# A change to a kernel

A Trainium2 kernel in raw Bass for eight cores. Each change is traced through the code before it is run; then its result is given, and at the end why.

## The inputs

The reference program's inputs, by name, type and shape, before any split over the cores:

~~~text
x: float32 [32, 256, 256]
cond_1024: float32 [32, 256]
L0_cond_router_w: float32 [8, 256]
L0_cond_router_t_w: float32 [8, 256]
L0_cond_router_bias: float32 [8]
L0_cond_sw1: float32 [512, 256]
L0_cond_sw3: float32 [512, 256]
L0_cond_sw2: float32 [256, 512]
L0_cond_rw1: float32 [8, 128, 256]
L0_cond_rw2: float32 [8, 256, 128]
L1_cond_Wx: float32 [256, 256]
L1_cond_Wh: float32 [256, 256]
L1_cond_b: float32 [256]
~~~

## The kernel

This version passes the check below. Parts that the changes do not touch are left out, as marked.

~~~python
# ... lines 1 to 3 stand in the diff
F32 = mybir.dt.float32
F32R = mybir.dt.float32r
F16 = mybir.dt.float16
ALU = mybir.AluOpType
ACT = mybir.ActivationFunctionType
AX = mybir.AxisListType
P = 128
CORES = 8
BATCH, TIME, DIM = 32, 256, 256
SEQS = BATCH // CORES
EXPERTS = 8
HIDDEN_SHARED = 512
KT = DIM // P
STEPS = 64
CHUNKS = TIME // STEPS
TOK = STEPS * SEQS
SHARED = HIDDEN_SHARED // P
BLOCKS = SHARED + EXPERTS
TILES = 2 * SHARED + EXPERTS
EPS = 1e-9
Z_SCALE = 2.0 ** 8
COND = 0
RW = COND + KT * SEQS
RT = RW + KT * EXPERTS
RB = RT + KT * EXPERTS
RANK = RB + EXPERTS
EYE = RANK + EXPERTS
WH = EYE + P
# ... lines 32 to 40 stand in the diff
UNIT_COLS = KT * P
UNIT_MMS = 6
CHUNK_MMS = len(UNITS) * UNIT_MMS
LOADS = [u.split() for u in ("T0", "T1", "T2 T3", "T4 T5", "T6 T7", "T8 T9", "D0 D1", "T10 T11", "D2 D3", "T12 T13",
                             "T14 T15", "D4 D5", "D6 D7", "D8 D9", "D10 D11")]
# ... lines 46 to 49 left out
for _piece in LOADS:
    _ends.append(_ends[-1] + len(_piece) * UNIT_COLS)
PIECES = list(zip(_ends, _ends[1:])) + [(WX, W_COLS)]
X_AFTER = (5, 7, 11)
def place(unit):
    return PLACES.index(unit) * UNIT_COLS
FIRST_SPLITS = [(place(f"T{i}"), place(f"T{i}") + 2 * UNIT_COLS) for i in (4, 6, 8, 10, 12, 14, 0, 2)]
LATER_SPLITS = ([(place(f"D{b}"), place(f"D{b}") + UNIT_COLS) for b in range(BLOCKS)]
                + [(WX + k * DIM, WX + (k + 1) * DIM) for k in range(KT)])
# ... lines 59 to 64 stand in the diff
TURN_STEP = 1
LOW_ROW = 32
BIAS_MMS = KT
INPUT_MMS = BIAS_MMS * 3 * KT
INPUT_LAG = 3
AHEAD, BEHIND = 2, 4
WARM_UPS = 9
def plan():
    blocks = [[], [-2] * AHEAD + [-1] * BEHIND] + [[] for _ in range(2, CHUNKS)]
    inputs = [[] for _ in range(CHUNKS)]
# ... lines 75 to 81 stand in the diff
                inputs[n] += [t] * INPUT_RATE
                free -= INPUT_RATE
        for _ in range(free):
            if len(blocks[c]) == CHUNK_MMS and c + 1 < CHUNKS:
                c += 1
            (blocks[c] if len(blocks[c]) < CHUNK_MMS else idle).append(t)
    assert all(inputs[n][-1] <= n * STEPS - 3 for n in range(1, CHUNKS))
    return blocks, inputs, idle
RATE, INPUT_RATE = 3, 2
MORE_STEPS = 8
BLOCK_STEPS, INPUT_STEPS, IDLE_STEPS = plan()
def work_tables(c):
    pe, act, dve = {}, {}, {}
    tile_step = {}
    for mm, t in enumerate(BLOCK_STEPS[c]):
        unit, n = UNITS[mm // UNIT_MMS], mm % UNIT_MMS
        pe.setdefault(t, []).append((unit[0], int(unit[1:]), n))
        if unit[0] == "T" and n == UNIT_MMS - 1:
            tile_step[int(unit[1:])] = t
    made = []
    for b in range(BLOCKS):
# ... lines 103 to 114 stand in the diff
        act.setdefault(split, []).append(("high", b))
        dve.setdefault(split + 1, []).append(("low", b))
    last = BLOCK_STEPS[c][-1]
    for k in range(KT):
        dve.setdefault(last + 1 + k, []).append(("residual", k))
        act.setdefault(last + 2 + k, []).append(("high_x1", k))
        dve.setdefault(last + 3 + k, []).append(("low_x1", k))
    for n, t in enumerate(INPUT_STEPS[c]):
        pe.setdefault(t, []).append(("I", n, 0))
# ... lines 124 to 130 stand in the diff
    t = 0
    for what, by in wants:
        while (any(t in ACT_WORK[c] for c in range(CHUNKS)) or any(t + 1 in DVE_WORK[c] for c in range(CHUNKS))
               or (t + 1) % GROUP == ADD_SLOT):
            t += 1
        assert t + 2 <= by, (what, t, by)
# ... lines 137 to 166 stand in the diff
            return ctx.enter_context(nc.sbuf_tensor(name, shape, dt))
        def pb(name, shape):
            return ctx.enter_context(nc.psum_tensor(name, shape, F32))
        def sem(name):
            return ctx.enter_context(nc.semaphore(name))
        probe = sb("probe", [P, 1])
        w_raw = sb("w_raw", [P, W_COLS])
        w_hi = sb("w_hi", [P, W_COLS], F32R)
        w_lo = sb("w_lo", [P, W_COLS], F32R)
        small = sb("small", [P, S_COLS])
        x = sb("x", [P, CHUNKS, KT, TOK])
        x_hi = sb("x_hi", [P, CHUNKS, KT, TOK], F32R)
        x_lo = sb("x_lo", [P, CHUNKS, KT, TOK], F32R)
        x1 = [sb(f"x1_{p}", [P, KT, TOK]) for p in range(2)]
        x1_hi = sb("x1_hi", [P, KT, TOK], F32R)
        x1_lo = sb("x1_lo", [P, KT, TOK], F32R)
        gate_bc = [sb(f"gate_bc{p}", [P, TOK // P, EXPERTS, P]) for p in range(2)]
        g = [sb(f"g{i}", [P, TOK]) for i in range(BLOCKS)]
        hs_first = sb("hs_first", [P, BLOCKS, TOK])
        u = [sb(f"u{i}", [P, TOK]) for i in range(2)]
        hs = [sb(f"hs{i}", [P, TOK]) for i in range(4)]
        hs_hi = [sb(f"hs_hi{i}", [P, TOK], F32R) for i in range(6)]
        hs_lo = [sb(f"hs_lo{i}", [P, TOK], F32R) for i in range(6)]
        cond_t = sb("cond_t", [P, KT, P])
        cond_s = sb("cond_s", [P, KT * SEQS])
        wh_hi = sb("wh_hi", [P, KT * DIM], F16)
        wh_lo = sb("wh_lo", [P, KT * DIM], F16)
        state_parts = [sb(f"state_parts{i}", [P, KT, 2 * SEQS], F16) for i in range(4)]
        b_raw = sb("b_raw", [LOW_ROW + 1, DIM])
# ... lines 196 to 202 stand in the diff
        gate_twice = sb("gate_twice", [P, TOK // P, LOW_ROW + EXPERTS])
        gate_parts = sb("gate_parts", [LOW_ROW + EXPERTS, TOK], F32R)
        pick = sb("pick", [LOW_ROW + EXPERTS, EXPERTS], F32R)
        rec = [pb(f"rec{p}", [P, 512]) for p in range(2)]
# ... lines 207 to 214 stand in the diff
                  for n in range(2)]
        probe_set = sem("probe_set")
        small_loaded = sem("small_loaded")
        wh_loaded = sem("wh_loaded")
        b_loaded = sem("b_loaded")
        x_loaded = [sem(f"x_loaded{c}") for c in range(CHUNKS)]
        w_loaded = [sem(f"w_loaded{i}") for i in range(len(PIECES))]
        comb_stored = sem("comb_stored")
# ... lines 223 to 228 left out
        gate_loaded = [sem(f"gate_loaded{c}") for c in range(CHUNKS)]
# ... lines 230 to 232 left out
        wx_scaled = sem("wx_scaled")
        x_hi_done = sem("x_hi_done")
        x_lo_done = sem("x_lo_done")
        t_bias_done = sem("t_bias_done")
# ... lines 237 to 249 stand in the diff
        block_done = sem("block_done")
        x1_done = sem("x1_done")
        x1_hi_done = sem("x1_hi_done")
        x1_lo_done = sem("x1_lo_done")
# ... lines 254 to 263 left out
        z_done = sem("z_done")
        h_hi_done = sem("h_hi_done")
        h_done = sem("h_done")
# ... lines 267 to 269 left out
        def z(t, m=None, steps=1):
            bank, at = rec[(t // STEPS) % 2], (t % STEPS) * SEQS
            if m is not None:
                return bank[:, m * TOK + at:m * TOK + at + steps * SEQS]
            return bank[:, 0:KT * TOK].rearrange("p (m n) -> p m n", m=KT)[:, :, at:at + SEQS]
        def state(t, steps=1):
            at = (t % GROUP) * SEQS
            return h[(t // GROUP) % 2][:, :, at:at + steps * SEQS]
        def high_part(t):
            return state_parts[(t - 1) % 4][:, :, SEQS:2 * SEQS]
        def low_part(t):
            return state_parts[t % 4][:, :, 0:SEQS]
        def up_bank(c, tile):
            return up[(c * TILES + tile) % UP_BANKS][:, 0:TOK]
        def piece_of(col):
            return next(i for i, (a, b) in enumerate(PIECES) if a <= col < b)
        def splits_to(col):
            return next(i for i, (a, b) in enumerate(SPLITS) if a <= col < b) + 1
# ... lines 288 to 290 left out
        def _(sp):
            def load_x(c):
                sp.dma_start(x[:, c], x_in[c]).then_inc(x_loaded[c], 16)
            def load_w(n):
                a, b = PIECES[n]
                sp.dma_start(w_raw[:, a:b], w_in[a * P:b * P].rearrange("(p n) -> p n", p=P)).then_inc(w_loaded[n], 16)
            load_x(0)
            for n in range(len(PIECES)):
                load_w(n)
                for c, after in enumerate(X_AFTER):
                    if n == after:
                        load_x(c + 1)
            sp.dma_start(small[:, WH:], s_in[:, WH:]).then_inc(wh_loaded, 16)
# ... lines 304 to 321 stand in the diff
                    sp.wait_ge(hs_done, (c + 1) * BLOCKS)
                    gates_in(c + 2)
                sp.wait_ge(out_done, (c + 1) * GROUPS)
                for k in range(KT):
                    store(c, k, slice(0, TOK))
            late = TOK - GROUP * SEQS
            sp.wait_ge(out_done, CHUNKS * GROUPS - 1)
            for k in range(KT):
                store(CHUNKS - 1, k, slice(0, late))
            sp.wait_ge(out_done, CHUNKS * GROUPS)
            store(CHUNKS - 1, slice(0, KT), slice(late, TOK))
            sp.wait_ge(out_stored, 16 * (KT * CHUNKS + 1))
        @block.tensor
        def _(pe):
            def mm(dst, w, v, start=False, stop=False):
                return pe.matmul(dst, w, v, start=start, stop=stop, skip_group_check=True)
            def time_bias():
                pe.wait_ge(cond_tiled, 1)
                for k in range(KT):
                    ins = mm(bias_bank[:, 0:EXPERTS], cond_t[:, k, :],
                             small[:, RT + k * EXPERTS:RT + (k + 1) * EXPERTS], k == 0, k == KT - 1)
                ins.then_inc(t_bias_done, 1)
            def logits(c):
                if c == 0:
                    pe.wait_ge(small_loaded, 16)
# ... lines 347 to 359 stand in the diff
                    pe.wait_ge(t_bias_copied, 1)
                    for n in range(TILES_OF):
# ... lines 362 to 370 stand in the diff
                if n == 0:
                    pe.wait_ge(picks_made, 2)
                    pe.wait_ge(gate_lo_done, 1)
                if n == 3:
                    pe.wait_ge(hs_done, SHARED + 2)
                for e in (2 * n, 2 * n + 1):
                    rows = pick[:, e:e + 1].broadcast_to([LOW_ROW + EXPERTS, P])
                    ins = mm(spread[e], rows, gate_parts[:, :], e % 2 == 0, True)
# ... lines 379 to 382 left out
                pe.wait_ge(w_lo_done, splits_to(col))
            def up_wait(c, i):
                back, prev = divmod(c * TILES + i - UP_BANKS, TILES)
                if c == 1 and i == 1:
# ... lines 387 to 397 stand in the diff
                pe.wait_ge(w_loaded[piece_of(col)], 16)
                if i == 0:
                    pe.wait_ge(x_loaded[0], 16)
                for k in range(KT):
                    ins = mm(up_bank(0, i), w_raw[:, col + k * P:col + (k + 1) * P], x[:, 0, k, :], k == 0, k == KT - 1)
                ins.then_inc(up_done, 1)
            def up_mm(c, i, n):
                part, k = divmod(n, KT)
# ... lines 406 to 420 left out
                ins = mm(up_bank(c, i), w[:, col:col + P], v[:, c, k, :], n == 0, n == UNIT_MMS - 1)
                if n == UNIT_MMS - 1:
                    ins.then_inc(up_done, 1)
            def down_whole(b, halves):
                pe.wait_ge(hs_done, b + 1)
                col = place(f"D{b}")
                pe.wait_ge(w_loaded[piece_of(col)], 16)
                for m in halves:
                    ins = mm(first_sums[m], w_raw[:, col + m * P:col + (m + 1) * P], hs_first[:, b, :],
                             b == 0, b == BLOCKS - 1)
                    if m == 0 and b == BLOCKS - 1:
# ... lines 432 to 434 left out
            def down_mm(c, b, n):
                part, m = divmod(n, KT)
                col = place(f"D{b}") + m * P
                if n == 0:
                    pe.wait_ge(hs_hi_done, (c - 1) * BLOCKS + b + 1)
# ... lines 440 to 445 left out
                if part == 2 and m == 0:
                    pe.wait_ge(hs_lo_done, (c - 1) * BLOCKS + b + 1)
                w = w_lo if part == 1 else w_hi
                v = hs_lo[b % 6] if part == 2 else hs_hi[b % 6]
                ins = mm(acc[:, m, :], w[:, col:col + P], v[:, :], b == 0 and n == 0, b == BLOCKS - 1 and part == 2)
                if n == UNIT_MMS - 1:
                    ins.then_inc(block_done, 1)
            def bias_mm(c, m):
                if c == 0 and m == 0:
                    pe.wait_ge(ones_set, 1)
                    pe.wait_ge(b_lo_done, 1)
                    pe.wait_ge(hs_done, BLOCKS)
                mm(rec[c % 2][:, m * TOK:(m + 1) * TOK], b_parts[:, m * P:(m + 1) * P], ones[:, :], m == 0)
            def input_whole(k):
                if k == 0:
                    pe.wait_ge(wx_scaled, 1)
                pe.wait_ge(x1_done, k + 1)
                for m in range(KT):
                    col = WX + k * DIM + m * P
                    ins = mm(rec[0][:, m * TOK:(m + 1) * TOK], w_raw[:, col:col + P], x1[0][:, k, :])
                if k == KT - 1:
                    ins.then_inc(input_done, 1)
            def input_mm(c, n):
# ... lines 469 to 478 left out
                ins = mm(rec[c % 2][:, m * TOK:(m + 1) * TOK], w[:, col:col + P], v[:, k, :])
                if n == INPUT_MMS - 1:
                    ins.then_inc(input_done, 1)
            def moe(c, t):
                for what, i, n in PE_WORK[c].get(t, ()):
                    if what == "T":
                        up_mm(c, i, n)
                    if what == "D":
# ... lines 487 to 491 left out
            def wh(part, k, m):
                return part[:, k * DIM + m * P:k * DIM + (m + 1) * P]
            def start_state():
                pe.wait_ge(wh_loaded, 16)
                pe.wait_ge(cond_scaled, 1)
                for m in range(KT):
                    for k in range(KT):
                        mm(z(0, m), small[:, WH + k * DIM + m * P:WH + k * DIM + (m + 1) * P],
                           cond_s[:, k * SEQS:(k + 1) * SEQS])
            def weights_low(t):
# ... lines 502 to 505 left out
                for m in range(KT):
                    for k in range(KT):
                        mm(z(t + 1, m), wh(wh_lo, k, m), high_part(t)[:, k, :])
            def weights_high(t):
                pe.wait_ge(h_lo_done, t + 1)
                if (t + 2) % STEPS:
                    for m in range(KT):
                        for k in range(KT):
                            ins = mm(z(t + 1, m, 2), wh(wh_hi, k, m), state_parts[t % 4][:, k, :])
                else:
                    for m in range(KT):
                        for k in range(KT):
                            ins = mm(z(t + 1, m), wh(wh_hi, k, m), low_part(t)[:, k, :])
# ... lines 519 to 521 left out
            def first_high(t):
                for m in range(KT):
                    for k in range(KT):
                        ins = mm(z(t + 1, m), wh(wh_hi, k, m), high_part(t)[:, k, :])
                ins.then_inc(first_high_done, 1)
            pe.wait_ge(ones_set, 1)
            for _ in range(WARM_UPS):
                mm(acc[:, :, :], ones[:, 0:P],
                   ones[:, :].rearrange("p (o n) -> p o n", o=1).broadcast_to([P, KT, TOK]), True)
            for what, n in map(parted, FIRST_PE):
                if what == "time_bias":
                    time_bias()
                if what == "logits":
                    logits(n)
                if what == "turn_gates":
                    turn_gates(n)
# ... lines 538 to 541 left out
                elif what == "T":
                    for mm_ in range(UNIT_MMS):
                        up_mm(0, n, mm_)
                if what == "D":
# ... lines 546 to 560 left out
            first_high(0)
            moe(1, -1)
            for t in range(TIME - 1):
                weights_low(t)
# ... lines 565 to 572 stand in the diff
        def _(act):
            def split(n):
                a, b = SPLITS[n]
                if a < WX:
# ... lines 577 to 581 left out
            def scale_wx():
                act.wait_ge(w_loaded[len(PIECES) - 1], 16)
                act.activation(w_raw[:, WX:W_COLS], w_raw[:, WX:W_COLS], ACT.Copy, scale=Z_SCALE
                               ).then_inc(wx_scaled, 1)
            def split_wh():
                act.wait_ge(wh_loaded, 16)
                act.activation(wh_hi[:, :], small[:, WH:WH + KT * DIM], ACT.Copy, scale=Z_SCALE).then_inc(wh_hi_done, 1)
            def split_x(c):
                act.wait_ge(x_loaded[c], 16)
                act.copy(x_hi[:, c], x[:, c]).then_inc(x_hi_done, 1)
            def part_x(n):
                c, k = FIRST_X + n // KT, n % KT
                act.wait_ge(x_loaded[c], 16)
                act.copy(x_hi[:, c, k], x[:, c, k]).then_inc(x_hi_done, 1)
            def split_bias():
                act.wait_ge(b_cleared, 2)
                act.wait_ge(b_loaded, 32)
                act.activation(b_parts[0:LOW_ROW + 1, :], b_raw[:, :], ACT.Copy, scale=Z_SCALE).then_inc(b_hi_done, 1)
            def scores(i):
                a, b = ROUTE_TILES[i]
                act.wait_ge(router_step[i], LOGIT_OPS)
                act.activation(per_token["score"][:, a:b, :], per_token["logit"][:, a:b, :], ACT.Sigmoid
                               ).then_inc(score_done, 1)
            def squash(c, b):
                tile = 2 * b if b < SHARED else b + SHARED
                act.wait_ge(up_done, c * TILES + tile + 1)
                if c > 0:
                    act.wait_ge(hs_done, (c - 1) * BLOCKS + b + 1)
# ... lines 610 to 616 stand in the diff
                if (c - 1) * BLOCKS + b >= 6:
                    act.wait_ge(block_done, c * BLOCKS + b - 5)
                act.copy(hs_hi[b % 6][:, :], hs[b % 4][:, :]).then_inc(hs_hi_done, 1)
            def high_x1(c, k):
# ... lines 621 to 623 left out
                act.copy(x1_hi[:, k, :], x1[c % 2][:, k, :]).then_inc(x1_hi_done, 1)
# ... lines 625 to 632 left out
            def later(t):
                what, n = ACT_LATER.get(t, ("", 0))
                if what == "split":
                    split(n)
                if what == "part_x":
                    part_x(n)
            def state_high(t):
                if t == 1 or t % STEPS == 0 and t > 0:
                    act.wait_ge(first_high_done, t // STEPS + 1)
                act.activation(high_part(t), z(t), ACT.Tanh, scale=1.0 / Z_SCALE).then_inc(h_hi_done, 1)
            def state_full(t):
                if t > 0:
                    act.wait_ge(z_done, t)
                act.activation(state(t), z(t), ACT.Tanh, scale=1.0 / Z_SCALE).then_inc(h_done, 1)
            act.dma_start(small[:, 0:WH], s_in[:, 0:WH]).then_inc(small_loaded, 16)
            act.wait_ge(probe_set, 1)
            act.activation(probe[:, :], probe[:, :], ACT.Sigmoid)
            for what, n in map(parted, FIRST_ACT):
                if what == "x":
                    split_x(n)
                if what == "split":
                    split(n)
                if what == "wx":
                    scale_wx()
                if what == "wh":
                    split_wh()
                if what == "bias":
# ... lines 660 to 667 stand in the diff
            state_high(0)
            state_full(0)
            state_high(1)
            moe(1, -1)
            for t in range(TIME - 1):
                state_full(t + 1)
                if t + 2 < TIME - 1:
                    state_high(t + 2)
# ... lines 676 to 681 stand in the diff
            pool.memset(ones[:, :].bitcast(F32), 1.0).then_inc(ones_set, 1)
            pool.memset(b_parts[:, :].bitcast(F32), 0.0).then_inc(b_cleared, 1)
            pool.memset(b_raw[:, :], 0.0).then_inc(b_cleared, 1)
            pool.memset(pick[:, :].bitcast(F32), 0.0).then_inc(picks_cleared, 1)
            pool.memset(gate_twice[:, :, :], 0.0).then_inc(gate_twice_cleared, 1)
            pool.wait_ge(small_loaded, 16)
            pool.tensor_copy(cond_t[:, :, :].rearrange("p k (t b) -> p k t b", b=SEQS),
                             small[:, COND:COND + KT * SEQS].rearrange("p (k o b) -> p k o b", k=KT, o=1)
                             .broadcast_to([P, KT, P // SEQS, SEQS])).then_inc(cond_tiled, 1)
        @block.vector
        def _(dve):
# ... lines 693 to 702 left out
            def low_wh():
                dve.wait_ge(wh_hi_done, 1)
                dve.scalar_tensor_tensor(out=wh_lo[:, :], in0=small[:, WH:WH + KT * DIM], scalar=Z_SCALE,
                                         in1=wh_hi[:, :], op0=ALU.mult, op1=ALU.subtract).then_inc(wh_lo_done, 1)
# ... lines 707 to 709 left out
            def each(v):
                p, n = v.shape
                return v.rearrange("p (t o) -> p t o", o=1).broadcast_to([p, n, EXPERTS])
            def per_expert(v, tiles):
                return v.rearrange("p (o e) -> p o e", o=1).broadcast_to([P, tiles, EXPERTS])
            def routing(i, op):
                a, b = ROUTE_TILES[i]
                n, done = b - a, router_step[i]
                logit, score, sel, hit, mask1, mask, comb = (
                    per_token[k][:, a:b, :] for k in ("logit", "score", "sel", "hit", "first", "mask", "comb"))
                top, den = (per_tile[k][:, a:b] for k in ("top", "den"))
# ... lines 721 to 727 stand in the diff
                else:
                    dve.wait_ge(done, op)
                if op == 0:
                    raw = turned[i][:, 0:n * EXPERTS].rearrange("p (t e) -> p t e", t=n)
                    ins = dve.tensor_tensor(logit, raw, t_bias_all, ALU.add)
                elif op == 1:
                    ins = dve.tensor_tensor(sel, score, bias, ALU.add)
# ... lines 735 to 738 left out
                elif op in (4, 10):
                    ins = dve.tensor_tensor(hit, hit, rank, ALU.mult)
# ... lines 741 to 744 left out
                elif op == 7:
                    ins = dve.scalar_tensor_tensor(out=sel, in0=mask1, scalar=-3.0e38, in1=sel, op0=ALU.mult,
                                                   op1=ALU.add)
                elif op == 13:
                    ins = dve.tensor_tensor(mask, mask1, mask, ALU.add)
                elif op == 14:
                    ins = dve.tensor_tensor(comb, mask, score, ALU.mult)
                elif op == 15:
                    ins = dve.tensor_reduce(den, comb, AX.X, ALU.add)
                elif op == 16:
                    ins = dve.scalar_tensor_tensor(out=mask, in0=each(den), scalar=EPS, in1=mask, op0=ALU.is_le,
                                                   op1=ALU.mult)
                elif op == 17:
                    ins = dve.tensor_scalar(den, den, EPS, None, ALU.add)
                elif op == 18:
                    ins = dve.reciprocal(den, den)
                elif op == 19:
                    ins = dve.tensor_tensor(comb, comb, each(den), ALU.mult)
                else:
                    out = comb
                    if i == 0:
# ... lines 766 to 768 left out
                        out = gate_twice[:, :, col:col + EXPERTS]
                    ins = dve.scalar_tensor_tensor(out=out, in0=mask, scalar=0.5, in1=comb, op0=ALU.mult, op1=ALU.max)
                ins.then_inc(done, 1)
            def split_gates():
                dve.wait_ge(comb_turned[0], 1)
                dve.tensor_copy(gate_parts[:, :], first_gates[0:LOW_ROW + EXPERTS, 0:TOK]).then_inc(gate_hi_done, 1)
                dve.wait_ge(gate_hi_done, 1)
# ... lines 776 to 784 stand in the diff
                for row in (0, LOW_ROW):
                    rows = slice(row, row + EXPERTS)
                    dve.tensor_copy(pick[rows, :], small[rows, EYE + row:EYE + row + EXPERTS]).then_inc(picks_made, 1)
            def scale_condition():
                dve.wait_ge(small_loaded, 16)
                dve.tensor_scalar(cond_s[:, :], small[:, COND:COND + KT * SEQS], Z_SCALE, None, ALU.mult
                                  ).then_inc(cond_scaled, 1)
            def copy_time_bias():
                dve.wait_ge(t_bias_done, 1)
                dve.tensor_copy(t_bias[:, :], bias_bank[:, 0:EXPERTS]).then_inc(t_bias_copied, 1)
            def low_bias():
                dve.wait_ge(b_hi_done, 1)
                rows = slice(LOW_ROW, LOW_ROW + 1)
# ... lines 798 to 815 stand in the diff
                else:
                    e = b - SHARED
                    if c == 0:
# ... lines 819 to 828 stand in the diff
                    dve.wait_ge(block_done, c * BLOCKS + b - 5)
                dve.tensor_tensor(hs_lo[b % 6][:, :], hs[b % 4][:, :], hs_hi[b % 6][:, :].bitcast(F32), ALU.subtract
                                  ).then_inc(hs_lo_done, 1)
            def residual(c, m):
                if c == 0 and m == 0:
                    dve.wait_ge(left_done, 1)
                elif c == 0 or m == 0:
                    dve.wait_ge(block_done, (c + 1) * BLOCKS)
                    if c >= 2:
                        dve.wait_ge(out_stored, 16 * KT * (c - 1))
                dve.scalar_tensor_tensor(out=x1[c % 2][:, m, :], in0=first_sums[m] if c == 0 else acc[:, m, :],
                                         scalar=1.0 / 3.0, in1=x[:, c, m, :],
                                         op0=ALU.mult, op1=ALU.add).then_inc(x1_done, 1)
            def low_x1(c, k):
                dve.wait_ge(x1_hi_done, (c - 1) * KT + k + 1)
                if c > 1:
                    dve.wait_ge(input_done, c)
                dve.tensor_tensor(x1_lo[:, k, :], x1[c % 2][:, k, :], x1_hi[:, k, :].bitcast(F32), ALU.subtract
# ... lines 847 to 854 stand in the diff
                        low(c, b)
                    if what == "residual":
                        residual(c, b)
                    if what == "low_x1":
                        low_x1(c, b)
            def later(t):
                what, n = DVE_LATER.get(t, ("", 0))
                if what == "split":
# ... lines 863 to 865 left out
            def add_states(n):
                dve.wait_ge(h_done, (n + 1) * GROUP)
                c, at = n // GROUPS, n % GROUPS * GROUP * SEQS
                tokens = x1[c % 2][:, :, at:at + GROUP * SEQS]
                dve.tensor_tensor(tokens, state(n * GROUP, GROUP), tokens, ALU.add).then_inc(out_done, 1)
# ... lines 871 to 873 left out
            for what, n in map(parted, FIRST_DVE):
                if what == "pick":
                    make_picks()
                if what == "cond":
                    scale_condition()
                if what == "time_bias":
                    copy_time_bias()
                if what == "bias":
                    low_bias()
                if what == "wh":
                    low_wh()
                if what == "low_x":
                    low_x(n)
                if what == "low":
                    low_split(n)
                if what in ("first_route", "later_route"):
# ... lines 890 to 899 stand in the diff
                    residual(0, n)
            state_low(0)
            for t in range(TIME - 1):
                if t + 1 < TIME - 1:
                    state_low(t + 1)
# ... lines 905 to 912 stand in the diff
def kernel(x, cond_1024, L0_cond_router_w, L0_cond_router_t_w, L0_cond_router_bias, L0_cond_sw1,
           L0_cond_sw3, L0_cond_sw2, L0_cond_rw1, L0_cond_rw2, L1_cond_Wx, L1_cond_Wh, L1_cond_b):
    import numpy as np
    import concourse.bacc as bacc
    from concourse.bass_utils import run_bass_kernel_spmd
# ... lines 918 to 922 left out
    x_np = np.asarray(x).reshape(CORES, SEQS, CHUNKS, STEPS, KT, P).transpose(0, 2, 5, 4, 3, 1)
    x_np = np.ascontiguousarray(x_np).reshape(CORES, CHUNKS, P, KT, TOK)
    w1, w3, wx = cols(L0_cond_sw1), cols(L0_cond_sw3), rows(L1_cond_Wx)
    sw2, rw1, rw2 = np.asarray(L0_cond_sw2), np.asarray(L0_cond_rw1), np.asarray(L0_cond_rw2)
    def unit(name):
        i = int(name[1:])
        if name[0] == "T" and i < 2 * SHARED:
            return (w3 if i % 2 else w1).reshape(P, KT, SHARED, P)[:, :, i // 2].reshape(P, UNIT_COLS)
        if name[0] == "T":
            return rw1[i - 2 * SHARED].reshape(P, KT, P).transpose(2, 1, 0).reshape(P, UNIT_COLS)
        if i < SHARED:
            return sw2[:, i * P:(i + 1) * P].T
        return rw2[i - SHARED].T
    w_np = np.concatenate([np.concatenate([unit(name) for name in piece], axis=1).reshape(-1) for piece in LOADS]
                          + [wx.reshape(-1)])
    bias = np.broadcast_to(np.asarray(L0_cond_router_bias)[None, :], (P, EXPERTS))
    rank = np.broadcast_to(np.arange(EXPERTS, 0, -1, dtype=np.float32)[None, :], (P, EXPERTS))
# ... lines 940 to 942 left out
    for n in range(CORES):
        cond = np.asarray(cond_1024)[n * SEQS:(n + 1) * SEQS]
        s_np = np.concatenate([cols(cond), cols(L0_cond_router_w), cols(L0_cond_router_t_w), bias, rank, eye,
                               rows(L1_cond_Wh)], axis=1)
        maps.append({"x_in": x_np[n], "w_in": w_np, "s_in": np.ascontiguousarray(s_np), "b_in": b_np})
    nc = bacc.Bacc("TRN2", target_bir_lowering=False, num_devices=CORES)
    ins = [nc.dram_tensor(n, a.shape, F32, kind="ExternalInput").ap() for n, a in maps[0].items()]
    scratch = nc.dram_tensor("scratch", (LATER_TILES * EXPERTS, P), F32, kind="Internal").ap()
    out = nc.dram_tensor("out", (P, CHUNKS, KT, TOK), F32, kind="ExternalOutput").ap()
    moe_rnn(nc, *ins, scratch, out)
    results = run_bass_kernel_spmd(nc, maps, core_ids=list(range(CORES))).results
    got = np.stack([np.asarray(r["out"]) for r in results])
    got = got.reshape(CORES, P, CHUNKS, KT, STEPS, SEQS).transpose(0, 5, 2, 4, 3, 1)
    return np.ascontiguousarray(got).reshape(BATCH, TIME, DIM)
~~~

## The check

Each version is built for the chip and then run in the instruction-level simulator with its race detector on. The run must end, and the outputs must be finite and agree with the reference within bounds. A version can fail by a data race, a semaphore race, a deadlock, NaN or inf, wrong values, a read of memory that it has not written, or a refusal by the build. The simulator fills memory that was never written with NaN and refuses most reads of bytes that still belong to an earlier tile.

## Change 1, to the kernel above

~~~diff
--- before.py
+++ after.py
@@ -1,3 +1,4 @@
+import math
 from contextlib import ExitStack
 import concourse.bass as bass
 from concourse import mybir
@@ -32,9 +33,11 @@
 S_COLS = WH + KT * DIM
 TILES_OF = TOK // P
 ALL_TILES = CHUNKS * TILES_OF
-ROUTE_TILES = [(0, TILES_OF), (TILES_OF, ALL_TILES)]
+ROUTE_TILES = [(0, TILES_OF), (TILES_OF, 2 * TILES_OF), (2 * TILES_OF, ALL_TILES)]
+PASSES = len(ROUTE_TILES)
 LATER_TILES = ALL_TILES - TILES_OF
-LOGIT_OPS, ROUTER_OPS = 1, [22, 21]
+LOGIT_OPS, ROUTER_OPS = 1, [22, 21, 21]
+LOGIT_STEPS = range(9, 41, 4)
 UP_BANKS = 3
 UNITS = ("T0 T1 T2 T3 T4 T5 D0 T6 T7 D1 T8 D2 T9 D3 T10 T11 D4 T12 D5 T13 D6 T14 D7 T15 "
          "D8 D9 D10 D11").split()
@@ -59,6 +62,7 @@
 SPLITS = FIRST_SPLITS + LATER_SPLITS
 FIRST_X = 2
 WHOLE_T = 4
+EARLY_D = 6
 GROUP = 16
 GROUPS = STEPS // GROUP
 ADD_SLOT = 3
@@ -75,7 +79,7 @@
     idle = []
     c = 1
     for t in range(TIME - 1):
-        free = RATE + (t < MORE_STEPS)
+        free = RATE + (t < MORE_STEPS) - (t in LOGIT_STEPS)
         for n in range(1, CHUNKS):
             whole, lagged = len(blocks[n]) == CHUNK_MMS, blocks[n] and blocks[n][-1] + INPUT_LAG <= t
             if whole and len(inputs[n]) < (BIAS_MMS + INPUT_MMS if lagged else BIAS_MMS):
@@ -103,12 +107,13 @@
         if b < SHARED:
             gate, value = tile_step[2 * b], tile_step[2 * b + 1]
             act.setdefault(gate + 1, []).append(("squash", b))
-            dve.setdefault(gate + 2, []).append(("half_silu", b))
+            dve.setdefault(gate + 2, []).append(("half", b))
             made.append(max(gate + 3, value + 1))
         else:
             tile = tile_step[b + SHARED]
             act.setdefault(tile + 1, []).append(("squash", b))
-            made.append(tile + 2)
+            dve.setdefault(tile + 2, []).append(("half", b))
+            made.append(tile + 3)
         dve.setdefault(made[b], []).append(("product", b))
     for b in range(BLOCKS):
         split = made[b] + (2 if made[b] + 1 in act else 1)
@@ -124,7 +129,8 @@
     return pe, act, dve
 PE_WORK, ACT_WORK, DVE_WORK = zip(*([{}] * 3 if c == 0 else work_tables(c) for c in range(CHUNKS)))
 def later_tables():
-    wants = [(("split", len(FIRST_SPLITS) + b), BLOCK_STEPS[1][UNITS.index(f"D{b}") * UNIT_MMS]) for b in range(BLOCKS)]
+    wants = [(("split", len(FIRST_SPLITS) + b), BLOCK_STEPS[1][UNITS.index(f"D{b}") * UNIT_MMS])
+             for b in range(EARLY_D, BLOCKS)]
     wants += [(("split", len(FIRST_SPLITS) + BLOCKS + k), INPUT_STEPS[1][BIAS_MMS]) for k in range(KT)]
     wants += [(("part_x", (c - FIRST_X) * KT + k), BLOCK_STEPS[c][0]) for c in range(FIRST_X, CHUNKS) for k in range(KT)]
     act, dve = {}, {}
@@ -137,30 +143,40 @@
         act[t], dve[t + 1] = what, what
         t += 1
     return act, dve
+def routing_steps():
+    steps = [LOGIT_STEPS[-1] + 2]
+    t = steps[0] + 2
+    while len(steps) < ROUTER_OPS[-1]:
+        busy = (any(t in DVE_WORK[c] for c in range(CHUNKS)) + (t in DVE_LATER) + (t % GROUP == ADD_SLOT))
+        steps += [t] * (2, 1, 0, 0)[busy]
+        t += 1
+    return steps
 FIRST_PE = (
     "T0 T1 time_bias logits0 T2 T3 T4 T5 T6 T7 T8 T9 D0 D1 T10 T11 turn_gates0 D2 T12 T13 spread0 spread1 spread2 "
-    "D3 T14 T15 left4 spread3 left5 left6 logits1 left7 left8 left9 logits2 left10 left11 right4 logits3 right5 right6 "
+    "D3 T14 T15 left4 spread3 left5 left6 logits1 left7 left8 left9 left10 left11 right4 right5 right6 "
     "right7 right8 start right9 right10 right11 inputs"
 ).split()
 FIRST_ACT = (
-    "x0 squash0 split0 scores0 squash1 split1 squash2 split2 squash3 split3 squash4 split4 squash5 x1 split5 split6 "
-    "split7 squash6 squash7 squash8 squash9 bias squash10 wh squash11 wx scores1 gelu"
+    "x0 squash0 split0 scores0 squash1 split1 squash2 split2 squash3 split3 squash4 split4 squash5 split5 squash6 "
+    "squash7 squash8 squash9 bias squash10 wh squash11 wx x1 split6 split7 scores1 split8 split9 split10 split11 split12 split13"
 ).split()
 FIRST_DVE = (
-    "low_x0 half_silu0 product0 cond pick time_bias first_route0 low0 first_route1 first_route2 first_route3 "
-    "first_route4 half_silu1 first_route5 first_route6 product1 low1 first_route7 first_route8 half_silu2 "
-    "first_route9 first_route10 product2 low2 first_route11 first_route12 half_silu3 first_route13 first_route14 "
+    "low_x0 half0 product0 cond pick time_bias first_route0 low0 first_route1 first_route2 first_route3 "
+    "first_route4 half1 first_route5 first_route6 product1 low1 first_route7 first_route8 half2 "
+    "first_route9 first_route10 product2 low2 first_route11 first_route12 half3 first_route13 first_route14 "
     "product3 low3 first_route15 first_route16 first_route17 first_route18 first_route19 first_route20 "
-    "first_route21 low4 low_x1 split_gates low5 low6 low7 bias wh product4 product5 product6 product7 product8 "
-    "product9 product10 product11 residual0 later_route0 later_route1 later_route2 later_route3 later_route4 later_route5 "
-    "later_route6 later_route7 later_route8 later_route9 later_route10 later_route11 later_route12 "
+    "first_route21 half4 low4 half5 split_gates low5 half6 half7 product4 product5 half8 product6 half9 product7 bias product8 "
+    "half10 product9 half11 product10 product11 wh later_route0 later_route1 later_route2 later_route3 later_route4 later_route5 "
+    "later_route6 later_route7 residual0 later_route8 later_route9 later_route10 later_route11 later_route12 "
     "later_route13 later_route14 residual1 later_route15 later_route16 later_route17 later_route18 later_route19 "
-    "later_route20"
+    "later_route20 low_x1 low6 low7 low8 low9 low10 low11 low12 low13"
 ).split()
 def parted(step):
     what = step.rstrip("0123456789")
     return what, int(step[len(what):] or 0)
 ACT_LATER, DVE_LATER = later_tables()
+ROUTING_STEPS = routing_steps()
+LAST_TURN = ROUTING_STEPS[-1] + 1
 def moe_rnn(nc, x_in, w_in, s_in, b_in, scratch, out):
     with ExitStack() as ctx:
         def sb(name, shape, dt=F32):
@@ -196,7 +212,7 @@
         b_parts = sb("b_parts", [P, DIM], F32R)
         ones = sb("ones", [P, TOK], F32R)
         t_bias = sb("t_bias", [P, EXPERTS])
-        comb_t = sb("comb_t", [LATER_TILES * EXPERTS, P])
+        comb_t = [None] + [sb(f"comb_t{i}", [(b - a) * EXPERTS, P]) for i, (a, b) in list(enumerate(ROUTE_TILES))[1:]]
         per_token = {n: sb(n, [P, CHUNKS * TOK // P, EXPERTS])
                      for n in ("logit", "score", "sel", "hit", "first", "mask", "comb")}
         per_tile = {n: sb(n, [P, CHUNKS * TOK // P]) for n in ("top", "den")}
@@ -207,8 +223,9 @@
         spare = [pb(f"spare{i}", [P, 512]) for i in range(2)]
         up = [pb(f"up{i}", [P, 512]) for i in range(UP_BANKS)]
         acc = pb("acc", [P, KT, TOK])
-        turned, bias_bank = [spare[1], up[2]], rec[0]
-        first_gates, later_gates = rec[0], spare[0]
+        turned, bias_bank = [spare[1], up[2], spare[0][:, GROUP * SEQS:]], rec[0]
+        turned_gates = [rec[0], spare[0], spare[0][:, TOK - P:TOK]]
+        first_gates = turned_gates[0]
         first_sums = [acc[:, 0, :], rec[1][:, 0:TOK]]
         h = [bank_[:, :].rearrange("p (m n) -> p m n", m=KT) for bank_ in (spare[1], spare[0])]
         spread = [bank_[:, n * TOK:(n + 1) * TOK] for bank_ in (rec[0], *spare, rec[0])
@@ -237,13 +254,13 @@
         t_bias_copied = sem("t_bias_copied")
         logits_done = sem("logits_done")
         score_done = sem("score_done")
-        router_step = [sem(f"router_step{i}") for i in range(2)]
+        router_step = [sem(f"router_step{i}") for i in range(PASSES)]
         left_done = sem("left_done")
-        comb_turned = [sem(f"comb_turned{i}") for i in range(2)]
+        comb_turned = [sem(f"comb_turned{i}") for i in range(PASSES)]
         comb_copied = sem("comb_copied")
         up_done = sem("up_done")
         act_done = sem("act_done")
-        u_done = sem("u_done")
+        half_done = sem("half_done")
         hs_done = sem("hs_done")
         hs_hi_done = sem("hs_hi_done")
         hs_lo_done = sem("hs_lo_done")
@@ -304,18 +321,20 @@
             sp.wait_ge(b_cleared, 2)
             for row in (0, LOW_ROW):
                 sp.dma_start(b_raw[row:row + 1, :], b_in).then_inc(b_loaded, 16)
-            def gates_out():
-                sp.wait_ge(comb_copied, 1)
-                sp.dma_start(scratch[:, :], comb_t[:, :]).then_inc(comb_stored, 16)
-                sp.wait_ge(comb_stored, 16)
+            def gates_out(i):
+                a, b = ((n - TILES_OF) * EXPERTS for n in ROUTE_TILES[i])
+                sp.wait_ge(comb_copied, i)
+                sp.dma_start(scratch[a:b, :], comb_t[i][:, :]).then_inc(comb_stored, 16)
+                sp.wait_ge(comb_stored, 16 * i)
             def gates_in(c):
                 rows = scratch[(c - 1) * 2 * EXPERTS:c * 2 * EXPERTS, :].rearrange("(o r) n -> o (r n)", o=1)
                 sp.dma_start(gate_bc[c % 2][:, :, :, :].rearrange("p s e n -> p (s e n)"),
                              rows.broadcast_to([P, EXPERTS * TOK])).then_inc(gate_loaded[c], 16)
             def store(c, k, cols):
                 sp.dma_start(out[:, c, k, cols], x1[c % 2][:, k, cols]).then_inc(out_stored, 16)
-            gates_out()
+            gates_out(1)
             gates_in(1)
+            gates_out(2)
             gates_in(2)
             for c in range(CHUNKS - 1):
                 if 1 <= c and c + 2 < CHUNKS:
@@ -347,13 +366,21 @@
                 if c > 0:
                     pe.wait_ge(x_loaded[c], 16)
                 if c == 1:
-                    pe.wait_ge(act_done, SHARED + 7)
+                    pe.wait_ge(half_done, SHARED + 7)
                 for i in range(TILES_OF):
-                    n = i if c == 0 else (c - 1) * TILES_OF + i
                     for k in range(KT):
-                        ins = mm(turned[c > 0][:, n * EXPERTS:(n + 1) * EXPERTS], x[:, c, k, i * P:(i + 1) * P],
-                                 small[:, RW + k * EXPERTS:RW + (k + 1) * EXPERTS], n == 0 and k == 0)
+                        ins = mm(turned[c][:, i * EXPERTS:(i + 1) * EXPERTS], x[:, c, k, i * P:(i + 1) * P],
+                                 small[:, RW + k * EXPERTS:RW + (k + 1) * EXPERTS], i == 0 and k == 0)
                 ins.then_inc(logits_done, 1)
+            def later_logit(n):
+                tile, k = divmod(n, KT)
+                c, i = 2 + tile // TILES_OF, tile % TILES_OF
+                if tile % TILES_OF == 0 and k == 0:
+                    pe.wait_ge(x_loaded[c], 16)
+                ins = mm(turned[2][:, tile * EXPERTS:(tile + 1) * EXPERTS], x[:, c, k, i * P:(i + 1) * P],
+                         small[:, RW + k * EXPERTS:RW + (k + 1) * EXPERTS], n == 0)
+                if n == len(LOGIT_STEPS) - 1:
+                    ins.then_inc(logits_done, 1)
             def turn_gates(i):
                 pe.wait_ge(router_step[i], ROUTER_OPS[i])
                 if i == 0:
@@ -362,9 +389,11 @@
                         ins = pe.transpose(first_gates[0:LOW_ROW + EXPERTS, n * P:(n + 1) * P], gate_twice[:, n, :],
                                            small[:, EYE:EYE + P])
                 else:
-                    pe.wait_ge(hs_done, SHARED + 4)
-                    ins = pe.transpose(later_gates[0:LATER_TILES * EXPERTS, 0:P],
-                                       per_token["comb"][:, TILES_OF:, :].rearrange("p t e -> p (t e)"),
+                    a, b = ROUTE_TILES[i]
+                    if i == 1:
+                        pe.wait_ge(hs_done, SHARED + 4)
+                    ins = pe.transpose(turned_gates[i][0:(b - a) * EXPERTS, 0:P],
+                                       per_token["comb"][:, a:b, :].rearrange("p t e -> p (t e)"),
                                        small[:, EYE:EYE + P])
                 ins.then_inc(comb_turned[i], 1)
             def spread_gates(n):
@@ -387,11 +416,11 @@
                     pe.wait_ge(router_step[1], LOGIT_OPS)
                 if back >= 0:
                     if prev >= 2 * SHARED:
-                        pe.wait_ge(act_done, back * BLOCKS + prev - SHARED + 1)
+                        pe.wait_ge(half_done, back * BLOCKS + prev - SHARED + 1)
                     elif prev % 2:
                         pe.wait_ge(hs_done, back * BLOCKS + prev // 2 + 1)
                     else:
-                        pe.wait_ge(u_done, back * SHARED + prev // 2 + 1)
+                        pe.wait_ge(half_done, back * BLOCKS + prev // 2 + 1)
             def up_whole(i):
                 up_wait(0, i)
                 col = place(f"T{i}")
@@ -565,8 +594,12 @@
                 weights_high(t)
                 if t == TURN_STEP:
                     turn_gates(1)
+                if t == LAST_TURN:
+                    turn_gates(2)
                 for c in range(1, CHUNKS):
                     moe(c, t)
+                if t in LOGIT_STEPS:
+                    later_logit(LOGIT_STEPS.index(t))
                 for _ in range(IDLE_STEPS.count(t)):
                     mm(up[0][:, 0:TOK], ones[:, 0:P], ones[:, :], True)
         @block.scalar
@@ -610,7 +643,7 @@
                 if b < SHARED:
                     ins = act.activation(g[b][:, :], up_bank(c, tile), ACT.Tanh, scale=0.5)
                 else:
-                    ins = act.activation(g[b][:, :], up_bank(c, tile), ACT.Gelu)
+                    ins = act.activation(g[b][:, :], up_bank(c, tile), ACT.Erf, scale=math.sqrt(0.5))
                 ins.then_inc(act_done, 1)
             def high(c, b):
                 act.wait_ge(hs_done, c * BLOCKS + b + 1)
@@ -660,8 +693,6 @@
                     split_bias()
                 if what == "scores":
                     scores(n)
-                if what == "gelu":
-                    act.activation(probe[:, :], probe[:, :], ACT.Gelu)
                 if what == "squash":
                     squash(0, n)
             act.wait_ge(input_done, 1)
@@ -676,6 +707,8 @@
                 for c in range(1, CHUNKS):
                     moe(c, t)
                 later(t)
+                if t == ROUTING_STEPS[0] + 1:
+                    scores(2)
         @block.gpsimd
         def _(pool):
             pool.memset(probe[:, :], 0.0).then_inc(probe_set, 1)
@@ -721,7 +754,7 @@
                 bias, rank, t_bias_all = (per_expert(v, n) for v in (
                     small[:, RB:RB + EXPERTS], small[:, RANK:RANK + EXPERTS], t_bias[:, :]))
                 if op == 0:
-                    dve.wait_ge(logits_done, (1, CHUNKS)[i])
+                    dve.wait_ge(logits_done, i + 1)
                     dve.wait_ge(t_bias_copied, 1)
                 elif op == LOGIT_OPS:
                     dve.wait_ge(score_done, i + 1)
@@ -776,9 +809,10 @@
                 low = slice(LOW_ROW, LOW_ROW + EXPERTS)
                 dve.tensor_tensor(gate_parts[low, :], first_gates[low, 0:TOK], gate_parts[low, :].bitcast(F32),
                                   ALU.subtract).then_inc(gate_lo_done, 1)
-            def copy_gates():
-                dve.wait_ge(comb_turned[1], 1)
-                dve.tensor_copy(comb_t[:, :], later_gates[0:LATER_TILES * EXPERTS, 0:P]).then_inc(comb_copied, 1)
+            def copy_gates(i):
+                dve.wait_ge(comb_turned[i], 1)
+                a, b = ROUTE_TILES[i]
+                dve.tensor_copy(comb_t[i][:, :], turned_gates[i][0:(b - a) * EXPERTS, 0:P]).then_inc(comb_copied, 1)
             def make_picks():
                 dve.wait_ge(small_loaded, 16)
                 dve.wait_ge(picks_cleared, 1)
@@ -798,18 +832,22 @@
                 dve.scalar_tensor_tensor(out=b_parts[rows, :], in0=b_raw[rows, :], scalar=Z_SCALE,
                                          in1=b_parts[rows, :].bitcast(F32), op0=ALU.mult, op1=ALU.subtract
                                          ).then_inc(b_lo_done, 1)
-            def half_silu(c, j):
-                dve.wait_ge(act_done, c * BLOCKS + j + 1)
-                if j >= 2:
-                    dve.wait_ge(hs_done, c * BLOCKS + j - 1)
-                dve.scalar_tensor_tensor(out=u[j % 2][:, :], in0=g[j][:, :], scalar=1.0, in1=up_bank(c, 2 * j),
-                                         op0=ALU.add, op1=ALU.mult).then_inc(u_done, 1)
+            def half(c, b):
+                dve.wait_ge(act_done, c * BLOCKS + b + 1)
+                if b < SHARED:
+                    if b >= 2:
+                        dve.wait_ge(hs_done, c * BLOCKS + b - 1)
+                    into, tile = u[b % 2], 2 * b
+                else:
+                    into, tile = g[b], b + SHARED
+                dve.scalar_tensor_tensor(out=into[:, :], in0=g[b][:, :], scalar=1.0, in1=up_bank(c, tile),
+                                         op0=ALU.add, op1=ALU.mult).then_inc(half_done, 1)
             def product(c, b):
                 into = hs_first[:, b, :] if c == 0 else hs[b % 4][:, :]
                 if (c - 1) * BLOCKS + b >= 4:
                     dve.wait_ge(hs_lo_done, (c - 1) * BLOCKS + b - 3)
                 if b < SHARED:
-                    dve.wait_ge(u_done, c * SHARED + b + 1)
+                    dve.wait_ge(half_done, c * BLOCKS + b + 1)
                     dve.wait_ge(up_done, c * TILES + 2 * b + 2)
                     dve.scalar_tensor_tensor(out=into, in0=u[b % 2][:, :], scalar=0.5,
                                              in1=up_bank(c, 2 * b + 1), op0=ALU.mult, op1=ALU.mult).then_inc(hs_done, 1)
@@ -819,10 +857,11 @@
                         dve.wait_ge(gate_spread, e // 2 + 1)
                     elif e == 0:
                         dve.wait_ge(gate_loaded[c], 16)
-                    dve.wait_ge(act_done, c * BLOCKS + b + 1)
+                    dve.wait_ge(half_done, c * BLOCKS + b + 1)
                     halves = [v.rearrange("p (s n) -> p s n", s=2) for v in (into, g[b][:, :])]
                     gates = spread[e].rearrange("p (s n) -> p s n", s=2) if c == 0 else gate_bc[c % 2][:, :, e, :]
-                    dve.tensor_tensor(halves[0], halves[1], gates, ALU.mult).then_inc(hs_done, 1)
+                    dve.scalar_tensor_tensor(out=halves[0], in0=halves[1], scalar=0.5, in1=gates,
+                                             op0=ALU.mult, op1=ALU.mult).then_inc(hs_done, 1)
             def low(c, b):
                 dve.wait_ge(hs_hi_done, (c - 1) * BLOCKS + b + 1)
                 if (c - 1) * BLOCKS + b >= 6:
@@ -847,8 +886,8 @@
                                   ).then_inc(x1_lo_done, 1)
             def moe(c, t):
                 for what, b in DVE_WORK[c].get(t, ()):
-                    if what == "half_silu":
-                        half_silu(c, b)
+                    if what == "half":
+                        half(c, b)
                     if what == "product":
                         product(c, b)
                     if what == "low":
@@ -890,10 +929,8 @@
                     routing(0 if what == "first_route" else 1, n)
                 if what == "split_gates":
                     split_gates()
-                if what == "copy_gates":
-                    copy_gates()
-                if what == "half_silu":
-                    half_silu(0, n)
+                if what == "half":
+                    half(0, n)
                 if what == "product":
                     product(0, n)
                 if what == "residual":
@@ -905,8 +942,13 @@
                 for n in range(1, CHUNKS):
                     moe(n, t)
                 later(t)
+                for op in range(ROUTER_OPS[2]):
+                    if ROUTING_STEPS[op] == t:
+                        routing(2, op)
                 if t == TURN_STEP + 1:
-                    copy_gates()
+                    copy_gates(1)
+                if t == LAST_TURN + 1:
+                    copy_gates(2)
                 if t >= GROUP and t % GROUP == ADD_SLOT:
                     add_states(t // GROUP - 1)
             add_states(TIME // GROUP - 1)
~~~

### Trace

1. The hunks in order.
 - `import math`.
 - Routing becomes three passes: (0,2), (2,4), (4,8). `LOGIT_STEPS` = 9,13,17,21,25,29,33,37.
 - `EARLY_D = 6`; `plan` gives up one matmul on each logit step.
 - `work_tables` gains a `half` for expert blocks; `later_tables` starts at D6; `routing_steps` is new.
 - The FIRST lists are reordered.
 - `comb_t` becomes two tiles.
 - PSUM: `turned[2]` = `spare[0]` columns 64 on; `turned_gates[2]` = `spare[0]` columns 128–255.
 - Semaphores become per pass; `u_done` becomes `half_done`.
 - SP stores the gates in two goes; PE gains `later_logit` and `turn_gates(2)`.
 - ACT uses Erf and gains `scores(2)`; DVE gains `half`, `routing(2, op)` and `copy_gates(i)`.

2. `plan`: does `inputs[n][-1] <= n * STEPS - 3` still hold for n=1? CHUNK_MMS = 28·6 = 168, with 6 placed before t=0. Steps 0–7 give 32. Steps 8–53 give 46·3 − 8 = 130. The sum is 168, so block 1 ends at t=53. Two bias matmuls go at 54; the lag allows the 12 input matmuls at 56–61. The last is 61, and the bound is 61. It holds exactly.

3. FIRST lists: is there a cycle?
 - T5 needs `half_done` 2 (half1), which follows first_route4. That needs scores0, and scores0 needs logits0, which is ahead of T5.
 - T11 (previous tile 8) needs `half_done` 5. half4 stands after first_route21, which needs scores0.
 - T12 needs half5, which precedes `split_gates`, and low4, which precedes half5.
 - T13 needs half6, after `split_gates`; that waits on turn_gates0, issued before T12.
 - T15 needs half8, after product4 and product5; these need spread0, issued earlier.
 - spread3 needs product5. logits1 needs `half_done` 11 (half10), after product8, which needs only spread2.
 - product10 needs spread3, which precedes logits1.
 - scores1 needs later_route0, which needs logits1. low6 to low13 follow splits that precede ACT's `input_done` wait.
 No cycle.

4. Counts. `logits_done`: logits0, logits1 and the last later_logit make 3, and pass 2 waits for 3. `score_done` for pass 2 is 3, from `scores(2)` at ACT step 40 after op 0 at DVE step 39; op 1 comes at 41 or later. `comb_copied` is 1 then 2, and `comb_stored` 16 then 32, with one DMA in flight at a time. Scratch rows 0–15 serve chunk 1 and 16–47 the others; `gates_in(1)` reads rows 0–15. These agree.

5. Arithmetic. Before the change an expert block gave Gelu·gate. Now it gives (erf(x·√0.5)+1)·x, then ·0.5·gate, which is the same function. Expert `half` writes into `g[b]`; `product` waits on `half_done`, and the next squash of `g[b]` waits on `hs_done`. Each DVE instruction has at most one tensor in PSUM: `up_bank` for `half`, `spread` for `product`. All legal.

6. Space: `comb_t` adds 512 bytes per partition. The large tiles come to about 190 KiB, of about 208 KiB usable, so it fits.

7. `later_tables`: the free ACT/DVE steps depend on the tables of step 2. About one step in three stays free in chunk 1, some 17 before t=53, against 10 wanted by then. This is an estimate; no failing assertion can be shown.

8. Accumulation bits in `spare[0]`. The logit at t=9 has start, which clears the bits of the whole bank; each later tile's first matmul finds them clear and overwrites, and k=1 adds. The Trainium skill (PSUM) says ACT writes neither set nor clear the bits. No other PE write to the bank falls between t=9 and 37. The numbers would be right if nothing collided.

9. Who else uses `spare[0]`? `h = [... for bank_ in (spare[1], spare[0])]`, so `h[1]` is `spare[0]`. `state(t)` uses `h[(t // GROUP) % 2]`, columns 0–63 and 256–319. It is `h[1]` for t = 16–31, 48–63, and so on. By bytes, logits at 64–95 and gates at 128–255 are disjoint from it.

10. By bank: at t=17, PE runs `weights_high(17)`, then `moe`, then `later_logit(2)`, writing `spare[0]` columns 72–79 on 128 partitions. ACT in loop step t=17 runs `state_full(18)`: it waits `z_done` 18, then writes `state(18)` at columns 8–11 and 264–267 of `spare[0]`. `z_done` counts the recurrent matmuls, which precede the logit in PE's queue. So ACT may start while PE is still in `moe` or in the logit. `later_logit` waits only on `x_loaded`, at its first tile of a chunk. Does another printed line order them? `weights_high(17)` waits `h_lo_done` 18, which concerns state 17, not 18. ACT's wait does not cover the logit, and PE does not wait for `state_full(18)` before it. They are unordered.

11. The same holds at t=21, 25 and 29. At t=35 DVE's `add_states(1)` reads `h[1]`, near the logits at 33 and 37. Twenty routing operations starting at 41, at roughly one a step, put `LAST_TURN` near 60. There PE's transpose and DVE's copy meet ACT writes of `h[1]` again.

12. Does the earlier code keep this apart? There the transpose at t=1 used `spare[0]` while `h[0]` was active, and its copy came before step 16. `pe.wait_ge(hs_done, SHARED + 4)` waits for both experts' spreads in that bank, though columns 0–127 overlap only expert 2's; that orders by bank. The Trainium skill (PSUM) states that a TensorE write beside a ScalarE write in one bank and quadrant collides even at disjoint columns, and that most colliding ScalarE writes are dropped.

13. Weighing. Waits, counts, plan and arithmetic close. What stays open is the unordered PE write against ACT write in the bank of `spare[0]`, first at t=17 and repeated after it. The likely failure is a PSUM bank conflict. The doubt is whether the detector judges by bank or only by bytes; by bytes alone the version would pass.

Verdict before the run: it fails with a data race (chance of passing: 40 in 100).

### Result

The version failed with a data race.

~~~text
PsumBankConflict: PSUM bank conflict (core 0): Activation WRITE(spare0) and the earlier PE WRITE(spare0) both use PSUM bank 2, partitions 0-31, and nothing orders them: the earlier instruction is PE instruction #360 and engine Activation is only synchronized with PE instructions through #357.
Prior Instruction I-634 :  PE Matmult out=[dt.float32@spare0_set+72:[[512, 128], [1, 8]]] in=[dt.float32@small_set+8:[[696, 128], [1, 8]], dt.float32@x_set+1152:[[2048, 128], [1, 128]]] start_tensor_calc=False stop_tensor_calc=False tile_size=(128, 128) tile_position=(0, 0) 
Current Instruction I-4044 : ACT Activation wait:S[z_done]>=18 out=[dt.float32@spare0_set+8:[[512, 128], [256, 2], [1, 4]]] in=[dt.float32@rec0_set+72:[[512, 128], [256, 2], [1, 4]], 0, 0.00390625, 0] func=ActivationFunctionType.Tanh  update:S[h_done]++1
~~~

## Trying a fix

Step 10 found it: PE's `later_logit(2)` at t=17 writes `spare0` from column 72, ACT's `state(18)` writes from 8 behind `z_done` 18. Pass 2's logits need `rec[1]`, unused until step 54; its gates, step 11's repeat, need the spare bank that `h` has left.

~~~diff
--- before.py
+++ after.py
@@ -177,5 +177,5 @@
 ACT_LATER, DVE_LATER = later_tables()
 ROUTING_STEPS = routing_steps()
-LAST_TURN = ROUTING_STEPS[-1] + 1
+LAST_TURN = next(t for t in range(ROUTING_STEPS[-1] + 1, TIME) if ADD_SLOT + 2 <= t % GROUP <= GROUP - 4)
 def moe_rnn(nc, x_in, w_in, s_in, b_in, scratch, out):
     with ExitStack() as ctx:
@@ -224,6 +224,6 @@
         up = [pb(f"up{i}", [P, 512]) for i in range(UP_BANKS)]
         acc = pb("acc", [P, KT, TOK])
-        turned, bias_bank = [spare[1], up[2], spare[0][:, GROUP * SEQS:]], rec[0]
-        turned_gates = [rec[0], spare[0], spare[0][:, TOK - P:TOK]]
+        turned, bias_bank = [spare[1], up[2], rec[1]], rec[0]
+        turned_gates = [rec[0], spare[0], spare[LAST_TURN // GROUP % 2]]
         first_gates = turned_gates[0]
         first_sums = [acc[:, 0, :], rec[1][:, 0:TOK]]
~~~

`input_whole` waits for both residuals, so `rec[1]` is read out before step 9, and the logits are read at step 39. The transpose falls at steps 5 to 12 of a group: `add_states` precedes it through `h_lo_done`, and the copy precedes ACT's next write there through `z_done`. The turn may slip to 69, likely still ahead of chunk 2's expert products. The main risk is a second fault in the reordered lists or later steps. Chance of passing: 79 in 100.

The patched version passed the check.

The run confirms that the logits in `rec[1]` and the gate turn in the spare bank that `h` is not using pass the check; the patched version was not run on a chip. It cures the fault by giving each access a bank free at that time, and adds no wait. Where the step after the last routing operation falls outside steps 5 to 12 of a group, it gives up turning the gates at once. Neither hunk was tested alone. The cause's "unused until step 54" holds only within the loop: `first_sums[1]` fills half of `rec[1]` before it.

## Why change 1 failed

The deciding rule is per bank and quadrant. The Trainium skill (PSUM) says that on a chip a TensorE write and a ScalarE write there collide even at disjoint columns, with error 1004 and mostly dropped ScalarE writes, so an overlap could lose states. Before the change, the later logits went to `up[2]` ahead of the loop, and the gates in `spare[0]` were copied out at step 2, long before state 16.

The trace in hindsight. Step 10 decided it: right pair, columns and wait. Step 3 is false where it says product8 "needs only spread2"; it also waits for `half_done` 9. That count comes from half8, ahead of it in the same queue, so it makes no cycle. Step 13's doubt is settled: the detector judges by bank. Step 10 took the place of the `z_done` increment from left-out lines; the message's instruction numbers support it. Steps 7 and 11 used estimates of free steps. Step 11 names `add_states(1)` as near the logits at 33 and 37, but near is not unordered: `weights_high(37)` waits for `h_lo_done` 38, which DVE gives after `add_states(1)`, and the order after the logit at 33 rests on the left-out waits of `state_low`. The later collisions of step 11 (t=21, 25 and 29, and the late turn) were not reached in the failing run; in the patched version the logits leave `spare[0]` and the turn uses the spare bank that `h` is not using.

To carry over. When a matmul result moves into unused columns of a PSUM bank, list every other engine's access to that bank in the same 32-partition quadrants over those steps and check that each pair is ordered, directly or through a chain of waits, since disjoint columns give no protection. An increment on an earlier matmul does not cover a later one on the same queue.
